# A change to a kernel

A Trainium2 kernel in raw Bass. Each change is traced through the code before it is run; then its result is given, and at the end why.

## The inputs

From the reference program:

~~~python
kernel_name = 'mk_conv_preact_d2_conv_nchw128_r2_6216d5'
~~~

The reference program's inputs, by name, type and shape:

~~~text
x: float32 [2, 64, 128, 128]
L0_conv_e0b0c1: float32 [64, 64, 3, 3]
L0_conv_e0b0c2: float32 [64, 64, 3, 3]
L0_conv_e0b1c1: float32 [64, 64, 3, 3]
L0_conv_e0b1c2: float32 [64, 64, 3, 3]
L0_conv_e1b0c1: float32 [64, 64, 3, 3]
L0_conv_e1b0c2: float32 [64, 64, 3, 3]
L0_conv_e1b0ds: float32 [64, 64, 1, 1]
L0_conv_e1b1c1: float32 [64, 64, 3, 3]
L0_conv_e1b1c2: float32 [64, 64, 3, 3]
L0_conv_e2b0c1: float32 [64, 64, 3, 3]
L0_conv_e2b0c2: float32 [64, 64, 3, 3]
L0_conv_e2b0ds: float32 [64, 64, 1, 1]
L0_conv_e2b1c1: float32 [64, 64, 3, 3]
L0_conv_e2b1c2: float32 [64, 64, 3, 3]
L0_conv_dec0w: float32 [64, 64, 2, 2]
L0_conv_dec1w: float32 [64, 64, 2, 2]
L1_conv_w_off: float32 [18, 64, 3, 3]
L1_conv_b_off: float32 [18]
L1_conv_w_def: float32 [64, 64, 3, 3]
~~~

## The kernel

This version passes the check below. Parts that the changes do not touch are left out, as marked.

~~~python
from contextlib import ExitStack
import numpy as np
import concourse.bass as bass
from concourse import mybir
F32 = mybir.dt.float32
BF16 = mybir.dt.bfloat16
I32 = mybir.dt.int32
ACT = mybir.ActivationFunctionType
ALU = mybir.AluOpType
AX = mybir.AxisListType
P = 128
BN_S = float(1.0 / np.sqrt(1.0 + 0.001))
IMAGES, CH, H0, W0 = 2, 64, 128, 128
BANK = 512
# ... lines 15 to 17 left out
K = 3
TAPS = K * K
PS = 4
# ... lines 21 to 24 left out
QUADS = W0 // PHASES + 2
SLOTS = 4
# ... lines 27 to 29 left out
PADH = H0 + 2 * HALO
STRIPS = H0 // PS
PATCHES = W0 // PS
WINDOWS = PATCHES // 2 + 1
OFFC = 2 * TAPS
PARTS = 3
BC_K = PARTS * OFFC + 3
HALF_K = PARTS * OFFC
CONSTS = 1 + 2 * K
SEL_K = HALF_K + CONSTS
HALF_W = W0 // 2
OFF_STRIP = PARTS * 2 * PS * HALF_W
QUAD = 4
OFF_COLS = (QUAD + 2) * PS * HALF_W
ODD_AT = 32
# ... lines 45 to 50 left out
PARTS_OF = 4
STEPS_OF = PARTS_OF * len(PAIRED)
PAIR_W = W0 // 2
V_ROWS = H0 // BLOCKS + 2
# ... lines 55 to 66 left out
TAP_PITCH = BANK + 2
EDGE_PITCH = W0 + 2
GROUP_BLOCKS = [(0, 3), (3, 6), (6, 9), (9, 12), (12, 14), (14, 16)]
GROUPS = len(GROUP_BLOCKS)
ACT_GROUPS = [0, 1, 3, 4, 5]
DVE_GROUPS = [2]
WEIGHED_AT = {1: [0, 1], 2: [2, 3], 3: [4, 5], 4: [6, 7, 8]}
GROUPS_AT = {5: [0], 6: [1, 2], 7: [3], 8: [4, 5]}
RESULT_AT = 5
VAL_PITCH = W0 + 2
COLS = 12
SUM_BANKS = (6, 7)
LAST_BANKS = (4, 5)
OFF_LOADS = 16 * 2 * PARTS * IMAGES
HALF_STRIP = BANK // 2
YSTEP = 8
CHUNKS = H0 // YSTEP
TILES8 = H0 // 8
class Level:
    def __init__(self, side, step):
        self.side = side
        self.rows = side // BLOCKS
# ... lines 89 to 91 left out
FULL, HALF, QUART = Level(H0, 4), Level(H0 // 2, 4), Level(H0 // 4, 8)
def turned_from(first, steps):
    return [(first + n) % steps for n in range(steps)]
# ... lines 95 to 97 left out
def tiles_needed(prev, prev_level, step, level, stride):
    lo, hi = level.step * step * stride - 1, (level.step * (step + 1) - 1) * stride + 1
    rows = [r % prev_level.rows for r in range(lo, hi + 1) if stride == 1 or r < prev_level.rows]
# ... lines 101 to 121 left out
def loop(eng, start, end):
    if end - start == 1:
        yield start
    elif end > start:
        with eng.Fori(start, end) as i:
            yield i
def build(nc, x, w4, w3, wds, wdec, woff, boff, wdef, wtaps, gmat, ident, sel, rampc, selg, places, out):
    es = ExitStack()
    with es:
        E = es.enter_context
        at = 0
        def place(name, shape, dt, offset):
            return nc.alloc_sbuf_tensor_at(name, shape, dt, offset=offset)
# ... lines 135 to 162 left out
        woffs = m("woffs", [P, TAPS, ODD_AT])
# ... lines 164 to 170 left out
        zeros_b = m("zeros_b", [P, OFF_STRIP], BF16)
        STAGE_AT = m.at
        stage = m("stage", [P, 2, 2, CHUNK, W0 + 2])
        tmp = Map(m.at)("tmp", [P, 4, BANK])
        mid = m("mid", [P, 2, 2, BANK])
# ... lines 176 to 180 left out
        offp = low("offp", [P, SLOTS, PARTS, BANK], BF16)
        turned = low("turned", [P, SLOTS, 2, BANK])
        off32 = low("off32", [P, SLOTS, BANK])
        offr = low("offr", [P, 2, BANK])
        offa = low("offa", [P, BANK])
# ... lines 186 to 195 left out
        tp = turn("tp", [P, 16, BANK])
        assert max(high.at, turn.at) <= m.at
        in_x = Map(X_AT)
        offs = in_x("offs", [P, 2, IMAGES, OFF_COLS], BF16)
        win = in_x("win", [P, 2, IMAGES, WINDOWS, CH])
        x1t = in_x("x1t", [P, 2, IMAGES, HALF_STRIP])
# ... lines 202 to 205 left out
        outt = in_u4("outt", [P, 2, IMAGES, HALF_STRIP])
# ... lines 207 to 209 left out
        dist = in_stage("dist", [P, DIST_RING, 2, BANK])
# ... lines 211 to 218 left out
        g_nought = m3("g_nought", [P, BANK])
        g_offs = m3("g_offs", [BC_K, BANK], BF16)
        g_rows = m3("g_rows", [P, YSTEP, CH])
        g_hat_x = m3("g_hat_x", [P, BANK])
        g_y = m3("g_y", [P, BANK])
        g_t = m3("g_t", [P, YSTEP, BANK])
        g_hat = m3("g_hat", [P, YSTEP, BANK])
        g_val = m3("g_val", [CH, BANK])
        g_x1 = m3("g_x1", [CH, BANK])
        g_out = m3("g_out", [CH, BANK])
        psum = E(nc.psum_tensor("psum", [P, 8, BANK], F32))
# ... lines 230 to 277 left out
        pm_out = [sem(f"pm_out{i}") for i in range(SLOTS)]
# ... lines 279 to 281 left out
        parts_out = [sem(f"parts_out{i}") for i in range(SLOTS)]
        pads_in = sem("pads_in")
# ... lines 284 to 292 left out
        offs_in = [sem(f"offs_in{i}") for i in range(2)]
        win_in = [sem(f"win_in{i}") for i in range(2)]
        x1_in = [sem(f"x1_in{i}") for i in range(2)]
# ... lines 296 to 304 left out
        out_done = [sem(f"out_done{i}") for i in range(2)]
# ... lines 306 to 322 left out
        g_conv = sem("g_conv")
        g_sum = sem("g_sum")
        g_stored = sem("g_stored")
        MARGIN_SEMS = [x1_out, *pm_out[0:2], *out_done, g_stored, *parts_out[0:2]]
        MARGIN, ONE = 16, 1
        ONE_SEMS = [final_rows, raw_added, g_hats, g_conv, g_sampled, g_abs, g_sum, g_taken]
        x1d = nc.dram_tensor("x1d", [IMAGES, CH, H0, W0], F32, kind="Internal").ap()
        pixd = nc.dram_tensor("pixd", [IMAGES, PADH, PHASES, QUADS, CH], F32, kind="Internal").ap()
        offd = nc.dram_tensor("offd", [IMAGES, ODD_AT, STRIPS + 2, PARTS * 2 * PS * HALF_W], BF16, kind="Internal").ap()
        RELU, IDENT = ACT.Relu, ACT.Identity
        def bank(b):
            return psum[:, b, :]
        def by_rows(ap, level):
            return ap.rearrange("p (r w) -> p r w", w=level.side)
        def band(t, level, slot, step):
            r0 = 1 + level.step * step
            return t[:, slot, r0:r0 + level.step, 1:1 + level.side]
# ... lines 340 to 350 left out
        def pair_banks(n, odd):
            first = 4 * (n % 2) + (0 if odd else 2)
            return psum[:, first:first + 2, :]
# ... lines 354 to 357 left out
        def x_chunk(chunk, first=0, n=CHUNK):
            r0 = 1 + CHUNK * chunk + first
            return X[:, :, r0:r0 + n, :]
        def margins(eng):
            n = 0
            for b in range(IMAGES):
                for row, quad in ((0, 0), (HALO + H0, QUADS - 1)):
                    above = pixd[b, row:row + HALO].rearrange("r s q c -> (r s q c)").rearrange("(p f) -> p f", p=P)
                    eng.dma_start(above, zeros[:, 0:above.shape[1]]).then_inc(MARGIN_SEMS[n], MARGIN)
                    beside = pixd[b, HALO:HALO + H0, 2 * (quad == 0):2 * (quad == 0) + 2, quad, :]
                    eng.dma_start(beside, zeros[:, 0:2 * CH].rearrange("r (s c) -> r s c", c=CH)
                                  ).then_inc(MARGIN_SEMS[n + 1], MARGIN)
                    n += 2
                for strip in (0, STRIPS + 1):
                    eng.dma_start(offd[b, 0:OFFC, strip, :], zeros_b[0:OFFC]).then_inc(pads_in, 16)
        def settled(eng):
            eng.sem_inc(carried, 1)
        def general(eng, unit, end=None):
            eng.wait_ge(flag_set, 1)
            wanted = eng.value_load(flag[0:1, 0:1], min_val=0, max_val=1)
            with eng.If(wanted > 0):
                with eng.Fori(0, IMAGES) as b:
                    with eng.Fori(0, TILES8) as t:
                        for opar in range(2):
                            unit(b, t, opar, b * (2 * TILES8) + (2 * t + opar))
# ... lines 383 to 388 left out
        def copy_group(j, g, copy):
# ... lines 390 to 392 left out
            dst = val[:, j, :, 1:1 + W0].rearrange("p m (h y) -> p h m y", y=HALF_W)[:, :, :, PS * g0:PS * g0 + w]
# ... lines 394 to 402 left out
        def _(sp):
            def load_x(b, q):
                sp.wait_ge(rows_free, b * 4 + q + 1)
                if not (isinstance(b, int) and b == 0):
                    sp.wait_ge(x1_out, MARGIN + (b * 8 * 16))
                for loc in range(2):
                    r0 = 32 * (2 * (q // 2) + loc) + 16 * (q % 2)
                    src = x[bass.ds(b, 1), :, r0:r0 + 16, :].rearrange("b c r w -> (b c) r w")
                    sp.dma_start(quarter(X, q)[CH * loc:CH * loc + CH], src).then_inc(x_in[q], 16)
            def raw_rows(b, q):
# ... lines 413 to 418 left out
                for loc in range(2):
                    r0 = 32 * (2 * (q // 2) + loc) + 16 * (q % 2)
                    src = x[bass.ds(b, 1), :, r0:r0 + 16, :].rearrange("b c r w -> (b c) r w")
                    sp.dma_start(raw[CH * loc:CH * loc + CH, q % 2], src).then_inc(raw_in[q % 2], 16)
            def store_parts(b, n):
                sp.wait_ge(off_split, b * 8 + (n + 1 + SLOTS))
                batch, loc = divmod(n, 2)
                first = 1 + 8 * (2 * (batch // 2) + loc) + 4 * (batch % 2)
                dst = offd[bass.ds(b, 1), :, first:first + 4, :].rearrange("b c s n -> (b s) c n")
                sp.dma_start(dst, offp[:, n % SLOTS].rearrange("c p n -> c (p n)")).then_inc(parts_out[n % SLOTS], 16)
            def store_pixels(b, n):
                sp.wait_ge(turn_taken, b * 16 + (2 * n + 4))
                slot, g = divmod(n, 4)
                for t in range(2):
                    for loc in range(2):
                        dst = pixd[bass.ds(b, 1), 64 * slot + 32 * loc + 8 * g + 4 * t + HALO, 0, 1, :]
                        dst = bass.AP(dst.tensor, dst.offset, [[QUADS * CH, 4 * PHASES], [1, PATCHES * CH]])
                        src = turned[:, n % SLOTS, t, RUN * CH * loc:RUN * CH * (loc + 1)]
                        sp.dma_start(dst, src).then_inc(pm_out[n % SLOTS], 16)
            def x1_rows(b, q):
                sp.wait_ge(final_rows, ONE + (b * 4 + q + 1))
                for loc in range(2):
# ... lines 441 to 455 stand in the diff
                    for h in range(2):
                        for q, (quad, phase, n) in enumerate(WIN_PARTS):
                            src = pixd[b, bass.ds(2 * PS * t + PS * j, 1), phase, (WINDOWS - 2) * h + quad]
                            src = bass.AP(src.tensor, src.offset, [[row, WIN], [QUADS * CH, n], [1, WINDOWS * CH]])
# ... lines 460 to 485 stand in the diff
                sp.dma_start(wdefs[:], wtaps).then_inc(sel_in, 16)
            def first_strips(b):
                sp.wait_ge(rows_free, 4 * IMAGES + 4)
                sp.wait_ge(x1_out, MARGIN + IMAGES * 8 * 16)
                for slot in range(2):
                    for b_ in range(IMAGES):
                        for h in range(2):
                            sp.dma_start(offs[CH * h + HALF_K:CH * h + SEL_K, slot, b_], rampc[h]).then_inc(sel_in, 16)
                for i in range(SLOTS):
                    sp.wait_ge(parts_out[i], MARGIN + (b * 32 + 16))
                sp.wait_ge(pads_in, IMAGES * 32)
                load_offs(0, 0)
                for i in range(2):
                    sp.wait_ge(pm_out[i], MARGIN + (b * 128 + 64))
                for margin in MARGIN_SEMS[3:]:
                    sp.wait_ge(margin, MARGIN)
# ... lines 502 to 507 stand in the diff
                    sp.dma_start(w3s[:, lo:hi], w3[:, lo:hi]).then_inc(w_in, 16)
                for dst, src in ((wdss, wds), (wdecs, wdec)):
                    sp.dma_start(dst[:], src).then_inc(w_in, 16)
            def image(b, then):
                weights(b)
# ... lines 513 to 552 left out
            for counted in (*pm_out[2:], *parts_out[2:]):
                sp.sem_inc(counted, MARGIN)
# ... lines 555 to 562 left out
            sp.dma_start(woffs[:], woff).then_inc(c_in, 16)
            sp.wait_ge(zeros_set, 1)
            margins(sp)
            for b in loop(sp, 0, IMAGES - 1):
                image(b, next_x)
            last_image(IMAGES - 1)
            sp.wait_ge(x1_out, MARGIN + (IMAGES * 8 * 16))
            for i in range(SLOTS):
                sp.wait_ge(pm_out[i], MARGIN + (IMAGES * 2 * 64))
                sp.wait_ge(parts_out[i], MARGIN + (IMAGES * 2 * 16))
            for margin in MARGIN_SEMS[3:]:
                sp.wait_ge(margin, MARGIN)
            sp.wait_ge(act_tiles, IMAGES * ACT_TILES + RING)
            sp.wait_ge(dve_tiles, IMAGES * DVE_TILES)
# ... lines 577 to 585 stand in the diff
                        if isinstance(t, int) and t == 0 and j == 0:
                            settled(sp)
                            sp.wait_ge(edge_made, 1)
                        load_windows(t + 1, j)
# ... lines 590 to 604 stand in the diff
                sp.dma_start(x1t[0:CH, 0, b, 0:W0], x1d[b, :, H0 - 1, :]).then_inc(x1_in[0], 16)
            strip_pair(STRIPS // 2 - 1, False)
            sp.wait_ge(strip_sum, STRIPS + 1)
# ... lines 608 to 614 stand in the diff
                    for h in range(2):
                        lo = (2 * part + h) * PS * HALF_W
                        src = offd[bass.ds(b, 1), 0:OFFC, bass.ds(2 * t + (opar + 1), 1), lo:lo + PS * HALF_W]
                        dst = g_offs[OFFC * part:OFFC * part + OFFC].rearrange("c (r h x) -> c r h x", h=2, x=HALF_W)[:, :, h, :]
                        sp.dma_start(dst, src.rearrange("b c s (r x) -> (b c) (s r) x", x=HALF_W)).then_inc(g_offs_in, 16)
                sp.dma_start(g_offs[BC_K - 3:BC_K], places[bass.ds(t, 1), opar].rearrange("t r n -> (t r) n")
                             ).then_inc(g_offs_in, 16)
                rows = lambda d: d[bass.ds(b, 1), :, bass.ds(8 * t, 8), :].rearrange("b c (two i) w -> two (b c) i w", two=2)[opar]
                sp.dma_start(g_x1[:].rearrange("c (i w) -> c i w", w=W0), rows(x1d)).then_inc(g_x1_in, 16)
                with sp.Fori(0, TAPS) as k:
                    with sp.Fori(0, CHUNKS) as y:
                        n = u * (TAPS * CHUNKS) + (k * CHUNKS + y)
                        sp.wait_ge(g_sampled, ONE + (n))
                        for phase in range(PHASES):
                            src = pixd[bass.ds(b, 1), bass.ds(YSTEP * y + HALO, YSTEP), phase, 1:1 + PATCHES, :]
# ... lines 630 to 632 left out
                sp.dma_start(rows(out), g_out[:].rearrange("c (i w) -> c i w", w=W0)).then_inc(g_stored, 16)
            sp.wait_ge(strip_sum, STRIPS + 1)
            sp.dma_start(g_sel[:], selg).then_inc(g_const, 16)
            sp.dma_start(g_wdef[:], wdef).then_inc(g_const, 16)
            def g_end():
                sp.wait_ge(g_stored, MARGIN + 16 * 2 * TILES8 * IMAGES)
# ... lines 639 to 641 left out
        def _(pe):
# ... lines 643 to 775 left out
            def offsets(b, batch):
# ... lines 777 to 780 left out
                for tap in range(TAPS):
# ... lines 782 to 784 left out
                    for rg in range(2):
                        for j in range(4):
                            o = psum[ODD_AT * j:ODD_AT * j + ODD_AT, (at + rg) % RING, :]
# ... lines 788 to 802 left out
            with pe.Fori(0, IMAGES) as b:
# ... lines 804 to 826 left out
                for batch in range(4):
                    offsets(b, batch)
                    turns(b, 4 * batch + 2)
                    turns(b, 4 * batch + 3)
            def distances(s, r, slot, count, n):
                j, ky = r % 2, n // K
                if n == 0 and r == 0:
                    pe.wait_ge(offs_in[slot], count)
                if isinstance(s, int) and s == 0 and n < 2:
# ... lines 836 to 839 left out
                lo = HALF_W * (PS * (r + 1) + 1 - ky)
                for axis in range(2):
                    for h in range(2):
                        for b in range(IMAGES):
                            of, to = slice(CH * h, CH * h + SEL_K), CH * side_of(b, h)
                            dst = psum[to:to + CH, 2 * dist_slot(j, n) + b, PS * HALF_W * axis:PS * HALF_W * (axis + 1)]
                            mm = pe.matmul(dst, sels[of, 2 * n + axis, :], offs[of, slot, b, lo:lo + PS * HALF_W], start=True,
                                           stop=True, skip_group_check=True)
                mm.then_inc(dist_made, 1)
            def edge_distances(e):
                lo = HALF_W * (PS * QUAD + 3 if e else PS)
                for axis in range(2):
                    for kx in range(K):
                        at = HALF_W * (K * axis + kx)
                        for h in range(2):
                            for b in range(IMAGES):
                                of, to = slice(CH * h, CH * h + SEL_K), CH * side_of(b, h)
                                mm = pe.matmul(psum[to:to + CH, b, at:at + HALF_W], sels[of, 2 * (2 * K * e + kx) + axis, :],
                                               offs[of, e, b, lo:lo + HALF_W], start=True, stop=True, skip_group_check=True)
                mm.then_inc(edge_dist, 1)
            def sample_group(s, j, count, g):
# ... lines 861 to 867 left out
                elif not (isinstance(s, int) and s == 0):
                    if g == 0:
                        pe.wait_ge(*group_taken(s - 1, GROUPS - 2))
                        if isinstance(s, int) and s == 1:
# ... lines 872 to 878 left out
                for block_ in range(g0, g1):
                    for b in range(IMAGES):
                        for h in range(2):
                            half = slice(CH * side_of(b, h), CH * side_of(b, h) + CH)
                            o = PS * HALF_W * b + PS * block_ + 1
                            rows = hat[half, j, o:o + TAPS * TAP_PITCH].rearrange("p (k n) -> p k n", n=TAP_PITCH)
                            rows = rows[:, :, 0:PS * HALF_W].rearrange("p k (r y) -> p k r y", y=HALF_W)[:, :, :, 0:PS]
# ... lines 886 to 890 left out
                if g == GROUPS - 1:
                    for side in range(2):
                        for b in range(IMAGES):
                            for h in range(2):
                                half = slice(CH * side_of(b, h), CH * side_of(b, h) + CH)
                                o = PS * HALF_W * b + side * (2 * TAP_PITCH + 2 + HALF_W - 1)
                                rows = hat[half, j, o:o + TAPS * TAP_PITCH].rearrange("p (k n) -> p k n", n=K * TAP_PITCH)
                                rows = rows[:, :, 0:PS * HALF_W].rearrange("p k (r y) -> p k r y", y=HALF_W)[:, :, :, 0]
                                lo = TAPS * PS * COLS + K * PS * side
                                dst = psum[CH * b:CH * b + CH, at + h, lo:lo + K * PS].rearrange("c (k r) -> c k r", r=PS)
# ... lines 901 to 903 left out
            def sample_edge(e, s, j):
# ... lines 905 to 908 left out
                for block_ in range(PATCHES // 2):
                    for b in range(IMAGES):
                        for h in range(2):
                            half = slice(CH * side_of(b, h), CH * side_of(b, h) + CH)
                            o = HALF_W * b + PS * block_ + 1
                            rows = hat_e[half, o:o + K * EDGE_PITCH].rearrange("p (k n) -> p k n", n=EDGE_PITCH)[:, :, 0:PS]
                            dst = psum[CH * b:CH * b + CH, 4 + h, 0:K * HALF_W].rearrange("c (k y) -> c k y", y=HALF_W)
                            pe.matmul(dst[:, :, PS * block_:PS * block_ + PS], win[half, j, b, block_ + h, :], rows,
                                      start=True, stop=True, skip_group_check=True)
                for side in range(2):
                    for b in range(IMAGES):
                        for h in range(2):
                            half = slice(CH * side_of(b, h), CH * side_of(b, h) + CH)
                            o = HALF_W * b + side * (2 * EDGE_PITCH + 2 + HALF_W - 1)
                            mm = pe.matmul(psum[CH * b:CH * b + CH, 4 + h, K * HALF_W + side:K * HALF_W + side + 1],
# ... lines 924 to 926 left out
            def weigh(s, j, ks):
                if ks[0] == 0:
# ... lines 929 to 931 left out
                    if isinstance(s, int) and s == 0:
# ... lines 933 to 938 left out
            def weigh_taps(j, ks, twos, banks):
                for k in ks:
                    ky, kx = divmod(k, K)
                    for two in twos:
                        for b in range(IMAGES):
                            half = slice(CH * b, CH * b + CH)
                            dst = psum[CH * two:CH * two + CH, banks[b], 0:HALF_STRIP]
                            w = wdefs[half, k, :]
                            cols = slice(kx, kx + W0)
                            if two == 0 and ky == 1:
                                pe.matmul(dst[:, 0:W0], w, val[half, 1 - j, PS * k + 3, cols], start=False, stop=False,
                                          skip_group_check=True)
                                pe.matmul(dst[:, W0:2 * W0], w, val[half, j, PS * k, cols], start=False, stop=False,
                                          skip_group_check=True)
                                continue
                            slot = 1 - j if two == 0 and ky == 0 else j
                            r0 = PS * k + (2 if two == 0 and ky == 0 else 0 if two == 0 else ky)
                            mm = pe.matmul(dst.rearrange("c (r w) -> c r w", w=W0), w, val[half, slot, r0:r0 + 2, cols],
# ... lines 957 to 959 left out
            def strip_step(s, r, win_count, slot, count, last=False):
                for n in range(UNITS):
                    if not last:
                        distances(s + 1, (r + 1) % QUAD, slot, count, n)
                    elif n == 0:
                        pe.wait_ge(dist_abs, UNITS * STRIPS)
                        settled(pe)
                        edge_distances(1)
                    if n in WEIGHED_AT and not (isinstance(s, int) and s == 0):
# ... lines 969 to 971 left out
            def quad(s0, slot, uses, win_uses, first=False, last=False):
                for r in range(QUAD):
                    end = last and r == QUAD - 1
                    ahead = r == QUAD - 1
                    strip_step(s0 + r, r, (win_uses + (r // 2 + 1)) * (16 * 2 * len(WIN_PARTS) * IMAGES), 1 - slot if ahead else slot,
                               OFF_LOADS * (uses + slot if ahead else uses) + OFF_LOADS, end)
                    if first and r == 0:
# ... lines 979 to 984 left out
            pe.wait_ge(offs_in[0], OFF_LOADS)
            settled(pe)
            edge_distances(0)
            for n in range(UNITS):
                distances(0, 0, 0, OFF_LOADS, n)
# ... lines 990 to 994 left out
            quad(0, 0, 0, 0, first=True)
            with pe.Fori(0, STRIPS // 8 - 1) as h:
                quad(8 * h + 4, 1, h, 4 * h + 2)
                quad(8 * h + 8, 0, h + 1, 4 * h + 4)
            quad(STRIPS - QUAD, 1, STRIPS // 8 - 1, STRIPS // 2 - 2, last=True)
            weigh(STRIPS - 1, 1, range(TAPS))
# ... lines 1001 to 1003 left out
            def g_unit(b, t, opar, u):
# ... lines 1005 to 1031 left out
        def _(act):
            def relu_rows(b, layer, dst, level):
                for pos, step in enumerate(ORDER[layer]):
                    for slot in range(2):
# ... lines 1036 to 1040 left out
                        if step == 0:
                            to, of = (slice(0, P), slice(0, P)) if slot else (slice(0, CH), slice(CH, P))
                            ins = act.activation(dst[to, 1 - slot, level.rows + 1, inner], src[of, 0, :], RELU, scale=BN_S)
                        if step == level.steps - 1:
                            to, of = (slice(CH, P), slice(0, CH)) if slot else (slice(0, P), slice(0, P))
                            ins = act.activation(dst[to, 1 - slot, 0, inner], src[of, level.step - 1, :], RELU, scale=BN_S)
# ... lines 1047 to 1071 left out
            def load_x(b, q):
                act.wait_ge(rows_free, b * 4 + q + 1)
                act.wait_ge(x1_out, MARGIN + (b * 8 * 16))
                for loc in range(2):
                    r0 = 32 * (2 * (q // 2) + loc) + 16 * (q % 2)
                    src = x[bass.ds(b, 1), :, r0:r0 + 16, :].rearrange("b c r w -> (b c) r w")
                    act.dma_start(quarter(X, q)[CH * loc:CH * loc + CH], src).then_inc(x_in[q], 16)
            def take_offsets(b, n):
                at = PE_AT["off"] + n
                src, slot = bank(at % RING), n % SLOTS
                act.wait_ge(pe_tiles, b * PE_TILES + (at + 1))
                act.wait_ge(off_split, b * 8 + (n + 1))
                act.wait_ge(parts_out[slot], MARGIN + (b * 32 + 16 * (n // SLOTS)))
                by_half = src.rearrange("p (r h x) -> p r h x", h=2, x=HALF_W)
                act.activation(off32[:, slot, :].rearrange("p (h r x) -> p r h x", h=2, x=HALF_W), by_half, IDENT,
                               bias=boffs[:, 0:1])
                act.activation(offp[:, slot, 0, :].rearrange("p (h r x) -> p r h x", h=2, x=HALF_W), by_half, IDENT,
                               bias=boffs[:, 0:1])
                act.activation(offa[:], src, ACT.Abs, bias=boffs[:, 0:1]).then_inc(act_tiles, 1)
                act.wait_ge(act_tiles, b * ACT_TILES + (RING + ACT_AT["off"] + n + 1))
                act.activation(offa[:], offa[:], RELU, bias=boffs[:, 1:2],
                               accum_out=excess[:, bass.ds(b, 1), n:n + 1].rearrange("p b t -> p (b t)")).then_inc(excess_done, 1)
                act.wait_ge(excess_done, b * 8 + (n + 1))
            def take_turned(b, n):
                use, slot = n // 2, n // 2 % SLOTS
                if n % 2 == 0:
                    act.wait_ge(pm_out[slot], MARGIN + (b * 128 + 64 * (use // SLOTS)))
# ... lines 1099 to 1110 left out
            def relu_x(b, i, p):
# ... lines 1112 to 1114 left out
                rows = x_chunk(CHUNKS_OF[i][p])[:, :, :, 1:1 + W0]
                act.activation(rows, rows, RELU).then_inc(x_relu, 1)
            def x_top(b):
                last = FULL.rows
                act.wait_ge(x_relu, b * (2 * PARTS_OF) + (PARTS_OF + CHUNKS_OF[3].index(PARTS_OF - 1) + 1))
                act.activation(X[CH:P, :, 0, 1:1 + W0], X[0:CH, :, last, 1:1 + W0], ACT.Copy)
                act.activation(X[0:CH, 1, 0, 1:1 + W0], X[CH:P, 0, last, 1:1 + W0], ACT.Copy).then_inc(x_halo, 1)
            def v_top(b, i):
# ... lines 1123 to 1126 left out
                to, of = v_rows(i, -1, 1)[:, 0], v_rows(i, FULL.rows - 1, 1)[:, 0]
                if i % 2:
                    act.activation(to[:, 1], of[:, 0], ACT.Copy)
                    act.activation(to[CH:P, 0], of[0:CH, 1], ACT.Copy)
                else:
                    act.activation(to[CH:P], of[0:CH], ACT.Copy)
                    act.activation(to[0:CH, 1], of[CH:P, 0], ACT.Copy)
                act.activation(to[0:CH, 0].rearrange("p v j -> p (v j)"), zeros[0:CH], ACT.Copy).then_inc(halo_top, 1)
            def v_bottom(b, i):
                act.wait_ge(v_made[V1], b * STEPS_OF + (PARTS_OF * i + MADE_IN[i].index(0) + 1))
                to, of = v_rows(i, FULL.rows, 1)[:, 0], v_rows(i, 0, 1)[:, 0]
                if i % 2:
                    act.activation(to[:, 0], of[:, 1], ACT.Copy)
                    act.activation(to[0:CH, 1], of[CH:P, 0], ACT.Copy)
                else:
                    act.activation(to[0:CH], of[CH:P], ACT.Copy)
                    act.activation(to[CH:P, 0], of[0:CH, 1], ACT.Copy)
                act.activation(to[CH:P, 1].rearrange("p v j -> p (v j)"), zeros[CH:P], ACT.Copy).then_inc(halo_bottom, 1)
            def norm1(b):
                act.wait_ge(gn_ready, b + 1)
                for chunk, first, n in ((3, 7, 1), (0, 0, 8), (1, 0, 8), (2, 0, 8), (3, 0, 7)):
                    rows = x_chunk(chunk, first, n)[:, :, :, 1:1 + W0]
# ... lines 1149 to 1201 left out
            def absolute(s, j, n, first=False):
                act.wait_ge(dist_made, UNITS * s + (n + 1))
                if n >= DIST_RING or not first:
# ... lines 1205 to 1214 left out
            def take_group(s, j, g):
                if g == ACT_GROUPS[0]:
                    if not (isinstance(s, int) and s < 1):
# ... lines 1218 to 1221 left out
                if g == GROUPS - 1:
                    act.wait_ge(vals_act, (len(ACT_GROUPS) + 1) * s + len(ACT_GROUPS))
                    for side in range(2):
                        lo = TAPS * PS * COLS + K * PS * side
                        at = 4 + 2 * (g % 2)
                        src = psum[:, at:at + 2, lo:lo + K * PS].rearrange("p h (a r) -> p h a r", r=PS)
                        cols = val[:, j, :, 2 * side:2 * side + W0].rearrange("p (a c r) (h y) -> p h a c r y", c=K, r=PS, y=HALF_W)
                        ins = copy(cols[:, :, :, 2 * side, :, (HALF_W - 1) * side], src)
                    ins.then_inc(vals_act, 1)
            def take_edge(e):
# ... lines 1232 to 1234 left out
                else:
                    act.wait_ge(strip_conv, 4 * (STRIPS - 1))
# ... lines 1237 to 1239 left out
                src = psum[:, 4:6, 0:K * HALF_W].rearrange("p h (k y) -> p h k y", y=HALF_W)
                copy(rows[:, :, 1:1 + W0].rearrange("p k (h y) -> p h k y", y=HALF_W), src).then_inc(edge_step, 1)
                act.wait_ge(edge_step, e + 1)
                copy(rows[:, 0, 0:W0:HALF_W], psum[:, 4:6, K * HALF_W])
                copy(rows[:, 2, HALF_W + 1:VAL_PITCH:HALF_W], psum[:, 4:6, K * HALF_W + 1]).then_inc(edge_taken, 1)
# ... lines 1245 to 1253 left out
            def edge_absolute(e):
                act.wait_ge(edge_dist, e + 1)
                if e:
                    act.wait_ge(prod_dve, UNITS * STRIPS)
                act.activation(dist[:, DIST_RING - 1, :, 0:K * W0], psum[:, 0:2, 0:K * W0], ACT.Abs).then_inc(edge_abs, 1)
# ... lines 1259 to 1264 left out
            with act.Fori(1, STRIPS // 2 - 1) as h:
                strip_step(2 * h, 0)
                strip_step(2 * h + 1, 1)
            strip_step(STRIPS - 2, 0)
            strip_step(STRIPS - 1, 1, last=True)
            take_edge(1)
            def g_unit(b, t, opar, u):
# ... lines 1272 to 1279 left out
        def _(dve):
            SHORTCUT = {"e1b0c2": "e1ds", "e2b0c2": "e2ds"}
# ... lines 1282 to 1301 left out
            def add_relu_rows(b, layer, dst, level):
                s = S_AT[layer]
                if layer in SHORTCUT:
                    ds = SHORTCUT[layer]
                    dve.wait_ge(act_tiles, b * ACT_TILES + (RING + ACT_AT[ds] + TILES_OF[ds]))
# ... lines 1307 to 1353 left out
            def terms(b, i, pos, vs):
                chunk = MADE_IN[i][pos]
                first = PARTS_OF * i + pos
# ... lines 1357 to 1359 left out
                if i % 2:
                    src = stage[:, (first - PARTS_OF) % 2]
# ... lines 1362 to 1365 left out
                    dst = v_rows(i, rows, n)[:, :, :, v, :].rearrange("p r s j -> p s r j")
                    dve.tensor_tensor(dst, a, c, op).then_inc(v_made[v], 1)
            def inner_terms(b, i, pos):
                if i == 0:
                    dve.wait_ge(normed, 5 * b + (pos + 2))
                elif i % 2:
                    if i == 1 and pos == 0:
                        for s in range(SLOTS):
                            dve.wait_ge(parts_out[s], MARGIN + (b * 32))
                            dve.wait_ge(pm_out[s], MARGIN + (b * 128))
                        dve.wait_ge(off_split, b * 8 + SLOTS)
                    dve.wait_ge(odd_taken, b * STEPS_OF + (PARTS_OF * (i - 1) + pos + 3))
                    dve.wait_ge(even_taken, b * STEPS_OF + (PARTS_OF * (i - 1) + pos + 3))
                else:
                    dve.wait_ge(x_relu, b * (2 * PARTS_OF) + (pos + 1))
                terms(b, i, pos, (V2, V3))
            def outer_terms(b, i, pos):
# ... lines 1383 to 1463 left out
            def norm2(b):
                s = S_AT["norm2"]
                for pos, (slot, step) in enumerate(NORM2):
# ... lines 1467 to 1474 left out
                    if pos in (5, 8, 13, 15):
                        first = 4 * (5, 8, 13, 15).index(pos)
                        for n in range(first, first + 4):
                            turn_rows(n)
                        dve.wait_ge(turn_ready, b * 16 + (first + 4))
# ... lines 1480 to 1501 left out
            def dec1_rows(b):
                dve.wait_ge(raw_added, ONE + (4 * b + 4))
                settled(dve)
                for n in range(4):
                    for u in range(4):
# ... lines 1507 to 1509 left out
                        rows = X[:, n // 2, r0:r0 + 15:2, 1 + l:1 + W0:2]
# ... lines 1511 to 1515 left out
            dve.memset(X[:, :, :, 0:W0 + 2:W0 + 1], 0.0)
            dve.memset(X[0:CH, 0, 0, 1:1 + W0], 0.0)
            dve.memset(stage[:, :, :, :, 0:W0 + 2:W0 + 1].rearrange("p u s r c -> p (u s r) c"), 0.0).then_inc(borders, 1)
# ... lines 1519 to 1552 left out
            def product(s, j, n):
                if n == 0 and not (isinstance(s, int) and s < 2):
# ... lines 1555 to 1558 left out
                lo = TAP_PITCH * n + n % K
                to = hat[:, j, lo:lo + BANK].rearrange("p (b n) -> p b n", b=IMAGES)
                dve.tensor_tensor(to, d[:, :, 0:PS * HALF_W], d[:, :, PS * HALF_W:], ALU.mult).then_inc(prod_dve, 1)
            def edge_product(e):
                d = dist[:, DIST_RING - 1, :, 0:K * W0]
# ... lines 1564 to 1568 left out
                taps = hat_e[:, 0:K * (EDGE_PITCH + 1)].rearrange("p (k n) -> p k n", n=EDGE_PITCH + 1)[:, :, 0:W0]
                two = d.rearrange("p b (a k x) -> p a k b x", a=2, x=HALF_W)
                dve.tensor_tensor(taps.rearrange("p k (b x) -> p k b x", b=IMAGES), two[:, 0], two[:, 1],
                                  ALU.mult).then_inc(edge_hats, 1)
            def take_group(s, j, g):
                if g == DVE_GROUPS[0] and not (isinstance(s, int) and s < 1):
                    dve.wait_ge(strip_conv, 4 * s)
                    settled(dve)
                dve.wait_ge(vals_made, GROUPS * s + (g + 1))
# ... lines 1578 to 1585 stand in the diff
                for n in range(UNITS):
                    if n == RESULT_AT and not (isinstance(s, int) and s == 0):
                        strip_result(s - 1, 1 - j, uses if j else uses - 1)
                    if not last:
                        hats(s + 1, 1 - j, n)
                        if n > 0:
# ... lines 1592 to 1602 left out
            for j in range(2):
                for kx in range(K - 1):
                    lo = kx * (TAP_PITCH + 1) + BANK
                    for ky in range(K):
                        at_ = lo + K * TAP_PITCH * ky
# ... lines 1608 to 1614 left out
            strip_step(1, 1, 1)
            with dve.Fori(1, STRIPS // 2 - 1) as h:
                strip_step(2 * h, 0, h + 1)
                strip_step(2 * h + 1, 1, h + 1)
            strip_step(STRIPS - 2, 0, STRIPS // 2)
# ... lines 1620 to 1627 stand in the diff
            def g_unit(b, t, opar, u):
                with dve.Fori(0, TAPS) as k:
                    tap = u * TAPS + k
                    def step(n):
                        dve.wait_ge(g_step, tap * G_STEPS + n)
# ... lines 1633 to 1658 left out
                dve.wait_ge(g_stored, MARGIN + (u * 16))
                dve.tensor_tensor(g_out[:], psum[0:CH, 3, :], g_x1[:], ALU.add).then_inc(g_sum, 1)
            dve.wait_ge(strip_sum, STRIPS + 1)
            general(dve, g_unit)
        @block.gpsimd
        def _(pool):
            pool.memset(zeros_b[:], 0.0)
            pool.memset(zeros[:], 0.0).then_inc(zeros_set, 1)
            pool.nop().then_inc(off_split, SLOTS)
# ... lines 1668 to 1675 left out
            with pool.Fori(0, IMAGES) as b:
# ... lines 1677 to 1686 left out
                for n in range(8):
                    u, slot = n % 2, n % SLOTS
# ... lines 1689 to 1692 left out
                    pool.tensor_tensor(offr[:, u, :], off32[:, slot, :], offp[:, slot, 0, :], ALU.subtract).then_inc(pool_step, 1)
                    step(1)
                    pool.tensor_copy(offp[:, slot, 1, :], offr[:, u, :]).then_inc(pool_step, 1)
                    step(2)
                    pool.tensor_tensor(offp[:, slot, 2, :], offr[:, u, :], offp[:, slot, 1, :], ALU.subtract).then_inc(pool_step, 1)
# ... lines 1698 to 1701 left out
            pool.wait_ge(strip_sum, STRIPS + 1)
# ... lines 1703 to 1706 left out
W_DMAS = len(W_CHUNKS) + 2
def selectors():
    s = np.zeros((2, CH, TAPS, 2, WIN * WIN), np.float32)
    wy = np.concatenate([np.repeat(np.arange(WIN), n) for _, _, n in WIN_PARTS])
    wx = np.concatenate([np.tile(PHASES * (quad - 1) + HALO + phase + np.arange(n), WIN) for quad, phase, n in WIN_PARTS])
    for k in range(TAPS):
        ky, kx = divmod(k, K)
        for part in range(PARTS):
            s[:, OFFC * part + 2 * k + 1, k, 0] = 1.0
            s[:, OFFC * part + 2 * k, k, 1] = 1.0
        s[:, HALF_K + 1 + K + kx, k, 0] = 1.0
        s[:, HALF_K + 1 + ky, k, 1] = 1.0
        s[:, HALF_K, k, 0] = HALO - wx
        s[:, HALF_K, k, 1] = HALO - wy
    return s.reshape(P, 2 * TAPS, CH).astype(np.dtype("bfloat16"))
def ramps():
    rows = PS * (QUAD + 2)
    r = np.zeros((2, CONSTS, rows, HALF_W), np.float32)
# ... lines 1725 to 1728 left out
    r[:, K, PS * QUAD + 3] = PS
    for h in range(2):
        for kx in range(K):
            u = HALF_W * h + np.arange(HALF_W) + kx - 1
# ... lines 1733 to 1735 left out
def column_selectors():
    s = np.zeros((BC_K, TAPS, 2, P), np.float32)
    for k in range(TAPS):
        ky, kx = divmod(k, K)
        for part in range(PARTS):
            s[OFFC * part + 2 * k + 1, k, 0] = 1.0
            s[OFFC * part + 2 * k, k, 1] = 1.0
# ... lines 1743 to 1747 left out
def places():
    r = np.ones((TILES8, 2, 3, 4, W0), np.float32)
    r[:, :, 0] = np.arange(W0)
    rows = 8 * np.arange(TILES8)[:, None, None] + 4 * np.arange(2)[None, :, None] + np.arange(4)[None, None, :]
    r[:, :, 1] = rows[..., None]
    return r.reshape(TILES8, 2, 3, BANK).astype(np.dtype("bfloat16"))
def kernel(**inputs):
# ... lines 1755 to 1760 left out
    for at in range(0, P, ODD_AT):
        boff[at:at + OFFC, 0] = inputs[L1 + "b_off"]
    part = np.arange(P)
    same_group = (part[:, None] % CH) // 2 == (part[None, :] % CH) // 2
# ... lines 1765 to 1772 left out
    woff = np.zeros((CH, TAPS, ODD_AT), np.float32)
    woff[:, :, 0:OFFC] = np.transpose(inputs[L1 + "w_off"], (1, 2, 3, 0)).reshape(CH, TAPS, OFFC)
# ... lines 1775 to 1795 left out
    aps = [nc.dram_tensor(n, a.shape, mybir.dt.from_np(a.dtype), kind="ExternalInput").ap() for n, a in arrays.items()]
    out = nc.dram_tensor("out", [IMAGES, CH, H0, W0], F32, kind="ExternalOutput").ap()
# ... lines 1798 to 1800 left out
~~~

## The check

Each version is built for the chip and then run in the instruction-level simulator with its race detector on. The run must end, and the outputs must be finite and agree with the reference within bounds. A version can fail by a data race, a semaphore race, a deadlock, NaN or inf, wrong values, a read of memory that it has not written, or a refusal by the build. The simulator fills memory that was never written with NaN and refuses most reads of bytes that still belong to an earlier tile.

## Change 1, to the kernel above

~~~diff
--- before.py
+++ after.py
@@ -441,15 +441,19 @@
                     r0 = 32 * (2 * (q // 2) + loc) + 16 * (q % 2)
                     dst = x1d[bass.ds(b, 1), :, r0:r0 + 16, :].rearrange("b c r w -> (b c) r w")
                     sp.dma_start(dst, quarter(X, q)[CH * loc:CH * loc + CH]).then_inc(x1_out, 16)
+            def load_half(q, slot, b, h):
+                for part in range(PARTS):
+                    lo = (2 * part + h) * PS * HALF_W
+                    src = offd[b, 0:OFFC, bass.ds(QUAD * q, QUAD + 2), lo:lo + PS * HALF_W]
+                    at = CH * h + OFFC * part
+                    dst = offs[at:at + OFFC, slot, b].rearrange("c (s n) -> c s n", s=QUAD + 2)
+                    sp.dma_start(dst, src).then_inc(offs_in[slot], 16)
             def load_offs(q, slot):
                 for b in range(IMAGES):
                     for h in range(2):
-                        for part in range(PARTS):
-                            lo = (2 * part + h) * PS * HALF_W
-                            src = offd[b, 0:OFFC, bass.ds(QUAD * q, QUAD + 2), lo:lo + PS * HALF_W]
-                            at = CH * h + OFFC * part
-                            dst = offs[at:at + OFFC, slot, b].rearrange("c (s n) -> c s n", s=QUAD + 2)
-                            sp.dma_start(dst, src).then_inc(offs_in[slot], 16)
+                        load_half(q, slot, b, h)
+            def offs_during(q, slot):
+                return [[(q, slot, 0, 0), (q, slot, 0, 1)], [(q, slot, 1, 0)], [(q, slot, 1, 1)], []]
             def load_windows(t, j):
                 row = PHASES * QUADS * CH
                 for b in range(IMAGES):
@@ -460,26 +464,25 @@
                             at = CH * side_of(b, h) + (0, 2 * WIN, 6 * WIN)[q]
                             sp.dma_start(win[at:at + n * WIN, j, b].rearrange("w p c -> w (p c)"), src).then_inc(win_in[j], 16)
             def strip_rows(d, t, j, two):
-                return d[:, :, bass.ds(2 * PS * t + (PS * j + 2 * two - 1), 2), :].rearrange("b c i w -> b c (i w)")
+                return d[:, :, bass.ds(2 * PS * t + (PS * j + 2 * two - 1), 2), :].rearrange("b c i w -> c b (i w)")
             def load_x1(t, j):
                 for two in range(2):
-                    for b in range(IMAGES):
-                        dst = x1t[CH * two:CH * two + CH, j, b]
-                        if isinstance(t, int) and t == 0 and j == 0 and two == 0:
-                            first = x1d[b, :, 0, :]
-                            src = bass.AP(first.tensor, first.offset, [[H0 * W0, CH], [0, 2], [1, W0]])
-                            sp.dma_start(dst.rearrange("c (i w) -> c i w", w=W0), src).then_inc(x1_in[j], 16)
-                        else:
-                            sp.dma_start(dst, strip_rows(x1d, t, j, two)[b]).then_inc(x1_in[j], 16)
+                    dst = x1t[CH * two:CH * two + CH, j]
+                    if isinstance(t, int) and t == 0 and j == 0 and two == 0:
+                        for i in range(2):
+                            first = x1d[:, :, 0, :].rearrange("b c w -> c b w")
+                            sp.dma_start(dst[:, :, W0 * i:W0 * (i + 1)], first).then_inc(x1_in[j], 16)
+                    else:
+                        sp.dma_start(dst, strip_rows(x1d, t, j, two)).then_inc(x1_in[j], 16)
             def store_strip(t, j):
                 sp.wait_ge(strip_sum, 2 * t + (j + 1))
                 for two in range(2):
-                    for b in range(IMAGES):
-                        src = outt[CH * two:CH * two + CH, j, b]
-                        if isinstance(t, int) and t == 0 and j == 0 and two == 0:
-                            sp.dma_start(out[b, :, 0, :], src[:, W0:2 * W0]).then_inc(out_done[j], 16)
-                        else:
-                            sp.dma_start(strip_rows(out, t, j, two)[b], src).then_inc(out_done[j], 16)
+                    src = outt[CH * two:CH * two + CH, j]
+                    if isinstance(t, int) and t == 0 and j == 0 and two == 0:
+                        first = out[:, :, 0, :].rearrange("b c w -> c b w")
+                        sp.dma_start(first, src[:, :, W0:2 * W0]).then_inc(out_done[j], 16)
+                    else:
+                        sp.dma_start(strip_rows(out, t, j, two), src).then_inc(out_done[j], 16)
             def sampling_constants():
                 sp.wait_ge(even_made, IMAGES * STEPS_OF)
                 sp.dma_start(sels[:], sel).then_inc(sel_in, 16)
@@ -502,6 +505,8 @@
                 for j in range(2):
                     load_windows(0, j)
                 load_offs(1, 1)
+                for j in range(2):
+                    load_x1(0, j)
             def weights(b):
                 sp.wait_ge(even_made, b * STEPS_OF + 3 * PARTS_OF)
                 for lo, hi in W_CHUNKS:
@@ -577,9 +582,7 @@
             sp.wait_ge(pe_tiles, IMAGES * PE_TILES)
             sp.wait_ge(turn_done, IMAGES * 16)
             sp.wait_ge(off_split, IMAGES * 8 + SLOTS)
-            for j in range(2):
-                load_x1(0, j)
-            def strip_pair(t, more=True):
+            def strip_pair(t, more=True, offsets=((), ())):
                 for j in range(2):
                     if more:
                         sp.wait_ge(vals_made, GROUPS * (2 * t + (j + 1)))
@@ -590,15 +593,15 @@
                     store_strip(t, j)
                     if more:
                         load_x1(t + 1, j)
+                    for of in offsets[j]:
+                        load_half(*of)
             strip_pair(0)
             strip_pair(1)
             with sp.Fori(0, STRIPS // 8 - 1) as h:
-                load_offs(2 * h + 2, 0)
-                strip_pair(4 * h + 2)
-                strip_pair(4 * h + 3)
-                load_offs(2 * h + 3, 1)
-                strip_pair(4 * h + 4)
-                strip_pair(4 * h + 5)
+                for slot in range(2):
+                    loads = offs_during(2 * h + (2 + slot), slot)
+                    strip_pair(4 * h + (2 + 2 * slot), True, loads[0:2])
+                    strip_pair(4 * h + (3 + 2 * slot), True, loads[2:4])
             strip_pair(STRIPS // 2 - 2)
             sp.wait_ge(strip_sum, STRIPS - 1)
             for b in range(IMAGES):
@@ -608,7 +611,7 @@
             for b in range(IMAGES):
                 sp.dma_start(out[b, :, H0 - 1, :], outt[0:CH, 0, b, 0:W0]).then_inc(out_done[0], 16)
             for j in range(2):
-                sp.wait_ge(out_done[j], MARGIN + (64 * (STRIPS // 2) + 32 * (1 - j)))
+                sp.wait_ge(out_done[j], MARGIN + (32 * (STRIPS // 2) + 32 * (1 - j)))
             def g_unit(b, t, opar, u):
                 sp.wait_ge(g_stored, MARGIN + (16 * u))
                 for part in range(PARTS):
@@ -1578,8 +1581,8 @@
                 copy_group(j, g, dve.tensor_copy).then_inc(vals_dve, 1)
             def strip_result(s, j, uses):
                 dve.wait_ge(strip_conv, 4 * (s + 1))
-                dve.wait_ge(x1_in[j], uses * 64)
-                dve.wait_ge(out_done[j], MARGIN + ((uses - 1) * 64))
+                dve.wait_ge(x1_in[j], uses * 32 + 16 * (1 - j))
+                dve.wait_ge(out_done[j], MARGIN + ((uses - 1) * 32))
                 dve.tensor_tensor(outt[:, j], psum[:, SUM_BANKS[0]:SUM_BANKS[1] + 1, 0:HALF_STRIP], x1t[:, j],
                                   ALU.add).then_inc(strip_sum, 1)
             def strip_step(s, j, uses, last=False):
@@ -1620,8 +1623,8 @@
             strip_step(STRIPS - 1, 1, STRIPS // 2, last=True)
             strip_result(STRIPS - 1, 1, STRIPS // 2)
             dve.wait_ge(strip_conv, 4 * STRIPS + 2)
-            dve.wait_ge(x1_in[0], 64 * (STRIPS // 2) + 32)
-            dve.wait_ge(out_done[0], MARGIN + 64 * (STRIPS // 2))
+            dve.wait_ge(x1_in[0], 32 * (STRIPS // 2) + (16 + 32))
+            dve.wait_ge(out_done[0], MARGIN + 32 * (STRIPS // 2))
             dve.tensor_tensor(outt[0:CH, 0, :, 0:W0], psum[0:CH, LAST_BANKS[0]:LAST_BANKS[1] + 1, 0:W0],
                               x1t[0:CH, 0, :, 0:W0], ALU.add).then_inc(strip_sum, 1)
             G_STEPS = 1 + 5 * CHUNKS
~~~

### Trace

1. The hunks, in order.
 - `load_offs` is split: `load_half(q, slot, b, h)` issues the three part loads into `offs`, incrementing `offs_in[slot]`. `offs_during` returns four lists of halves.
 - `strip_rows` now yields `c b (i w)`. `load_x1` and `store_strip` move both images per DMA (`x1t`, `outt`, `x1_in`, `out_done`).
 - `first_strips` gains `load_x1(0, j)`, which is removed from behind the `act_tiles` … `off_split` waits.
 - `strip_pair` takes `offsets` and issues those halves at the end of each `j`.
 - The `Fori` drops its two `load_offs` calls and passes `offs_during` pieces to the pairs.
 - Wait constants for `out_done` and `x1_in` change in SP and in the DVE `strip_result` and tail.

2. Shapes. `dst = x1t[CH * two:CH * two + CH, j]` is [64, 2, 256]. `strip_rows` gives [64, 2, 256]: channel, image, two rows of 128. For the first strip, `x1d[:, :, 0, :]` reordered is [64, 2, 128], and `dst[:, :, W0 * i:W0 * (i + 1)]` is [64, 2, 128]. The store `src[:, :, W0:2 * W0]` is [64, 2, 128] as well. On the SBUF side, partitions come from dim 0 and the later dims stay inside the row, as the Trainium skill's SBUF page requires. The shapes agree.

3. Do the `x1_in` counts agree?
 - At t=0, j=0, `two=0` issues two DMAs and `two=1` one, so 48; at j=1 the first use gives 32. Each later use adds 32.
 - `uses * 32 + 16 * (1 - j)` gives 48, 80, … for j=0 and 32, 64, … for j=1.
 - After 16 uses `x1_in[0]` is 528, and the two loads of row H0-1 make 560. The tail waits `32 * 16 + 48 = 560`.
 These are exact. `load_x1(t + 1, j)` follows a `strip_sum` wait that consumed the former use, so two uses of one slot are not in flight together.

4. Do the `out_done` counts agree? Every use stores two DMAs, 32, the first strip included. `(uses - 1) * 32` covers the earlier store. At the end slot 0 has 16·32 plus two last-row stores, 544, and slot 1 has 512; `32 * 16 + 32 * (1 - j)` matches. `MARGIN` is one margin DMA on each of these semaphores. Exact too.

5. Does the earlier `load_x1(0, j)` overwrite live bytes of X? In the printed order, `offs` takes 2·2·1536·2 = 12288 bytes, `win` 2·2·17·64·4 = 17408, so `x1t` lies at 29696 to 33792 of the X region. A 34-row slot at 520 bytes per row is 17680 bytes, which puts `x1t` in rows 23 to 30 of slot 1. Those are rows that `load_x(b, 3)` overwrites after only `rows_free` and `x1_out`. `first_strips` waits `rows_free, 4 * IMAGES + 4` and `x1_out, MARGIN + IMAGES * 8 * 16`, the same guards at their final values. The second wait also orders the reads of `x1d` behind the stores. By the Trainium skill's DMA page, a full completion count means the data has landed. The suspicion closes on those two waits.

6. Can the delayed `offs` writes hit readers? `offs_during(2h+2, 0)` first issues in pair 4h+2, j=0, behind `strip_sum` 8h+5. The last distances of the old quad in slot 0, strip 8h+3, are issued in PE step 8h+2. The later position leaves this write safe.

7. The delayed loads may instead come too late for their reader. When does PE need quad 2h+2? Take h=0. `quad(8 * h + 4, 1, h, 4 * h + 2)` has s0=4, slot=1, uses=0. At r=3 it calls `strip_step(7, 3, …, 0, count)` with `count = OFF_LOADS * (uses + slot) + OFF_LOADS` = 192·1 + 192 = 384. Inside, n=0 comes first: `distances(s + 1, (r + 1) % QUAD, slot, count, n)` is `distances(8, 0, 0, 384, 0)`. Its first wait is `if n == 0 and r == 0: pe.wait_ge(offs_in[slot], count)`. PE stops there, in step 7 before n=1, until `offs_in[0]` is 384.

8. What supplies the 384? `load_offs(0, 0)` gave 12·16 = 192. In the loop at h=0, slot 0:
 - pair 2, j=0: two halves, 96, total 288, after `strip_sum >= 5`.
 - pair 2, j=1: one half, total 336, after `strip_sum >= 6`.
 - pair 3, j=0: half (2, 0, 1, 1), total 384, after `store_strip(3, 0)`, whose first line is `sp.wait_ge(strip_sum, 2 * t + (j + 1))`, that is 7.
 Without the last half the semaphore stays at 336.

9. Can `strip_sum` reach 7 while PE waits? Strip s raises it to s+1, so 7 is the result of strip 6. DVE issues that in its step 7 as `strip_result(s - 1, …)` at `n == RESULT_AT`, behind `dve.wait_ge(strip_conv, 4 * (s + 1))` = 28. The weighing that feeds `strip_conv` runs on PE `if n in WEIGHED_AT and not (isinstance(s, int) and s == 0)`, at n=1 to 4. The call is left out, but skipping s=0 and the final `weigh(STRIPS - 1, 1, range(TAPS))` after the last quad show that step s weighs strip s-1. Strip 6's sampling groups run at n=5 to 8 of step 6 (`GROUPS_AT`), so its values are not complete before that. Its weighing therefore stands in step 7, n=1 to 4, after the n=0 wait.

10. The cycle: PE waits for `offs_in[0] >= 384`; SP issues the last 48 only after `strip_sum >= 7`; DVE raises it only after `strip_conv >= 28`; that needs PE past its wait. The removed `load_offs(2 * h + 2, 0)` stood before pair 2, needing at most `strip_sum` 4, so this dependency did not exist. Slot 1 repeats it: the last half of quad 3 comes after `strip_sum >= 11`, while step 11 needs it at n=0.

11. Weighing. The counts, shapes and the early `x1t` load close. The `offs` half placed in the third strip closes a cycle that does not depend on timing: SP, DVE and PE all stop in strip 7. The forecast is a hang in the first loop trip.

Verdict before the run: it deadlocks (chance of passing: 4 in 100).

### Result

The version deadlocked.

~~~text
DeadlockException: Deadlock detected!
simulate(): machine quiescent with 8 timeline(s) still parked — deadlock:
  Core 0: SP waits for DVE, DVE waits for ACT, ACT waits for PE, PE waits for SP.
  The program has branches, so an instruction said to be still to come may never run.
  Core 0: SP is stuck at I-836 (DMACopy, kernel.py:485): strip_sum (Sem187) is 6 and must be >= 7. DVE I-11690 (TensorTensor, kernel.py:1586) adds 1 on each pass of its loop, and DVE is stuck in that loop at I-11730; 5 more instructions would add to it.
  Core 0: DVE is stuck at I-11730 (TensorScalarPtr, kernel.py:1555): dist_abs (Sem180) is 72 and must be >= 73. ACT I-10282 (Activation, kernel.py:1215) adds 1 on each pass of its loop, and ACT is stuck in that loop at I-10369; 26 more instructions would add to it.
  Core 0: ACT is stuck at I-10369 (EventSemaphore, just before kernel.py:1215): dist_made (Sem179) is 72 and must be >= 73. PE I-5545 (Matmult, kernel.py:849) adds 1 on each pass of its loop, and PE is stuck in that loop at I-12598; 98 more instructions would add to it.
  Core 0: PE is stuck at I-12598 (FusedRegOps, just before kernel.py:849): offs_in0 (Sem173) is 336 and must be >= 384. SP I-623 (DMACopy, kernel.py:450) adds 16 on each pass of its loop, and SP is stuck in that loop at I-836; 11 more instructions would add to it.
  Core 0: PL is stuck at I-12385 (Memset, kernel.py:1706): strip_sum (Sem187) is 6 and must be >= 33. DVE I-11690 (Tensor
~~~

## Trying a fix

Steps 7 to 10 found it: PE holds at `offs_in0` 336 of 384, SP at `strip_sum` 6 of 7; DVE and ACT close the ring at 72 of 73. All four halves must be issued by the second `offs_during` list; this one line mends both slots.

~~~diff
--- before.py
+++ after.py
@@ -454,5 +454,5 @@
                         load_half(q, slot, b, h)
             def offs_during(q, slot):
-                return [[(q, slot, 0, 0), (q, slot, 0, 1)], [(q, slot, 1, 0)], [(q, slot, 1, 1)], []]
+                return [[(q, slot, 0, 0), (q, slot, 0, 1)], [(q, slot, 1, 0), (q, slot, 1, 1)], [], []]
             def load_windows(t, j):
                 row = PHASES * QUADS * CH
~~~

All 192 increments now follow `strip_sum` 8h+6 for slot 0 and 8h+10 for slot 1, sums that PE's previous step feeds. Totals stay the same. The moved half still follows the old quad's last distances, so no overwrite race arises. The remaining risk is a fault in the batched `x1t` and `outt` transfers or the tail counts, which the hang hid; those counts close exactly. Chance of passing: 90 in 100.

The patched version passed the check.

The pass confirms the moved half and, in the simulator, the batched `x1t` and `outt` transfers; the patched version was not run on a chip. It cures the fault but gives up the third stage of the spread. The forecast's "All 192 increments now follow `strip_sum` 8h+6" is wrong: the first 96 follow 8h+5, and 8h+9 in slot 1. The forecast's "must" holds only while the halves are issued after `store_strip`. Issuing the half before `store_strip` in the third strip, untested, would keep that stage.

## Why change 1 failed

The rule comes from the code: a load must not wait on work that follows its own consumer. Before the change, `load_offs` stood ahead of both pairs, in the first trip behind `strip_sum` 4 at most for quad 2 and 8 for quad 3, sums that rest on PE steps before the ones that need those quads. A chip would hang too (not run): the Trainium skill's page on hangs names unsatisfiable semaphore waits as a cause.

The trace in hindsight. The trace's forecast was right. Steps 7 and 8 decided it, and the message matched both counts.

Step 11 is false where it lets SP stop in strip 7 too: SP stands in pair 3, j=0, at the store of strip 6; PE and DVE stop in step 7. Step 10's cycle leaves out ACT: `strip_conv >= 28` is a true condition for strip 6's result, but DVE parks earlier, on `dist_abs`, so the message's cycle runs through ACT.

Step 9 rested on left-out lines for the weighing and for where strip 6 is sampled; the n=0 order in DVE closes the cycle without them. Step 5 relied on the left-out layout of X. The patched version keeps the early `load_x1`, the merged image DMAs and their counts, so its pass settles those doubts, for the simulator only. The failing run never reached slot 1's repeat; the patched version runs past it.

To carry over. When a prefetch is split and spread over later iterations, take its last piece: compare the wait in front of it with the first wait on its full count, and check that the first does not need work issued after the second.
